# A change to a kernel

A Trainium2 kernel in raw Bass. Each change is traced through the code before it is run; then its result is given, and at the end why.

## The inputs

From the reference program:

~~~python
kernel_name = 'mk_perceiver_d1_seqx_r4_20a85d'
~~~

The reference program's inputs, by name, type and shape:

~~~text
x: float32 [8, 64, 256]
ctx_768: float32 [8, 1601, 192]
mask_BxS2_bk0: bool [8, 1601]
L0_xattn_ln_x_g: float32 [192]
L0_xattn_ln_x_b: float32 [192]
L0_xattn_ln_l_g: float32 [256]
L0_xattn_ln_l_b: float32 [256]
L0_xattn_qn_g: float32 [64]
L0_xattn_kn_g: float32 [64]
L0_xattn_Wq: float32 [256, 256]
L0_xattn_Wkv: float32 [512, 192]
L0_xattn_Wlkv: float32 [512, 256]
L0_xattn_Wo: float32 [256, 256]
L0_xattn_bo: float32 [256]
L0_attn_mu0: float32 [256]
L0_attn_W_x0: float32 [160, 256]
L0_attn_W_x2: float32 [256, 160]
L0_attn_x_bias: float32 [5, 256]
L0_attn_W_r: float32 [128, 256]
L0_attn_W_w1: float32 [64, 256]
L0_attn_W_w2: float32 [128, 64]
L0_attn_b_w2: float32 [128]
L0_attn_W_k: float32 [128, 256]
L0_attn_W_v: float32 [256, 256]
L0_attn_W_g: float32 [256, 256]
L0_attn_bonus: float32 [4, 32]
L0_attn_gn_weight: float32 [256]
L0_attn_gn_bias: float32 [256]
L0_attn_W_o: float32 [256, 256]
L0_ffn_gate_w: float32 [16, 256]
L0_ffn_e_bias: float32 [16]
L0_ffn_gate_proj: float32 [16, 128, 256]
L0_ffn_up_proj: float32 [16, 128, 256]
L0_ffn_down_proj: float32 [16, 256, 128]
L0_ffn_shared_gate_w: float32 [128, 256]
L0_ffn_shared_up_w: float32 [128, 256]
L0_ffn_shared_down_w: float32 [256, 128]
~~~

## The kernel

This version passes the check below. Parts that the changes do not touch are left out, as marked.

~~~python
from contextlib import ExitStack
import numpy as np
import concourse.bass as bass
from concourse import mybir
F32 = mybir.dt.float32
BF16 = mybir.dt.bfloat16
U8 = mybir.dt.uint8
I32 = mybir.dt.int32
ALU = mybir.AluOpType
ACT = mybir.ActivationFunctionType
AX = mybir.AxisListType
P = 128
B, T, D = 8, 64, 256
S, DC = 1601, 192
H, DH = 4, 64
NT = B * T // P
HALF = DC // 2
W = HALF + 1
FULL = S // P
TAIL = S - FULL * P
NG = (FULL + 1) // 2 + 1
KEYS = S + T
NPAIR = H // 2
CH = 512
NCH = -(-KEYS // CH)
STEPS = NPAIR * NCH
NE, INTER, TOPK, TOPG, NGRP = 16, 128, 4, 2, 4
LEVELS = 6
LN_EPS = 1e-5
MASKED = -1e30
ARENA = 33600
NXH = 3
def constants():
    i = np.arange(P)
    same = i[:, None] // T == i[None, :] // T
    u, pos = i[:, None], i[None, :]
    sums = np.zeros((P, LEVELS, P), np.float32)
    pick = np.zeros((P, LEVELS, T), np.int32)
    for lv in range(LEVELS):
        m = 1 << lv
        right = (pos // m) % 2 == 1
        sums[:, lv] = same & (u // m == pos // m) & np.where(right, u < pos, u > pos)
        s, t = (i % T)[:, None], np.arange(T)[None, :]
        pick[:, lv] = (s // (2 * m) == t // (2 * m)) & ((s // m) % 2 == 0) & ((t // m) % 2 == 1)
    e = np.arange(NE)
    return {
        "c_ident": np.eye(P, dtype=np.float32),
        "c_sums": sums,
        "c_pick": pick,
        "c_head": (i[:, None] // 32 == np.arange(4)[None, :]).astype(np.float32),
        "c_row": (np.arange(B)[:, None, None] == np.arange(B)[None, :, None]).astype(np.float32) * np.ones((B, B, P), np.float32),
        "c_before": (e[None, :] < e[:, None]).astype(np.float32).reshape(1, NE * NE),
        "c_gbefore": (np.arange(4)[None, :] < np.arange(4)[:, None]).astype(np.float32).reshape(1, 16),
    }
def build(nc, a, out):
    x_dram = a["x"].rearrange("b t d -> (b t) d").rearrange("(i p) d -> p i d", p=P)
    out_dram = out.rearrange("b t d -> (b t) d").rearrange("(i p) d -> p i d", p=P)
    with ExitStack() as ctx:
        def sb(name, shape, dt=F32):
            return ctx.enter_context(nc.sbuf_tensor(name, shape, dt))
        def sem(name):
            return ctx.enter_context(nc.semaphore(name))
        ps = [ctx.enter_context(nc.psum_tensor(f"bank{i}", [P, 512], F32)) for i in range(8)]
        score_bank, k_bank, tx_bank, tp_bank, y_bank = ps[0:4], ps[4], ps[5], ps[6], ps[7]
        arena = sb("arena", [P, ARENA])
        def carve(at, *shapes):
            views = []
            for shape in shapes:
                n = int(np.prod(shape[1:]))
                v = arena[0:shape[0], at:at + n]
                if len(shape) == 3:
                    v = v.rearrange("p (a b) -> p a b", a=shape[1])
                if len(shape) == 4:
                    v = v.rearrange("p (a b c) -> p a b c", a=shape[1], b=shape[2])
                views.append(v)
                at += n
            assert at <= ARENA, at
            return (*views, at)
        ident = sb("ident", [P, P])
        sums = sb("sums", [P, LEVELS, P])
# ... lines 81 to 83 left out
        before = sb("before", [P, NE * NE])
# ... lines 85 to 97 left out
        bo = sb("bo", [1, D])
        wx0 = sb("wx0", [P, 2, 160])
        wx2a = sb("wx2a", [P, D])
        wx2b = sb("wx2b", [32, D])
        wr = sb("wr", [P, 2, 128])
        wk = sb("wk", [P, 2, 128])
        ww1 = sb("ww1", [P, 2, 64])
        ww2 = sb("ww2", [65, 128])
        wv = sb("wv", [P, 2, D])
        wg = sb("wg", [P, 2, D])
        wo2 = sb("wo2", [P, 2, D])
        gnw = sb("gnw", [P, D])
        gnb = sb("gnb", [P, D])
        gatew = sb("gatew", [P, 2, NE])
        ebias = sb("ebias", [P, NE])
        mask_bias = sb("mask_bias", [B, KEYS], BF16)
        X = sb("X", [P, NT, D])
        big = sb("big", [P, NT, D])
        st = sb("st", [P, NT, 6])
        mv = sb("mv", [P, NT, 2])
        rs = sb("rs", [P, NT])
        xT = sb("xT", [P, 2, B * T])
        qkss = sb("qkss", [P, 2 * NT * H])
        qkr = sb("qkr", [P, 2 * NT * H])
        oT = sb("oT", [P, NPAIR, B * T])
        *cx, at = carve(0, *[(P, FULL + 1, DC)] * 2)
        *xh, at = carve(at, *[(P, FULL + 1, 2 * W)] * NXH)
        at_kT1 = at + NPAIR * S
        *kT, at = carve(at, *[(P, NPAIR, S)] * 2)
        *pr, at = carve(at, *[(P, KEYS)] * 2)
        *pT, at = carve(at, *[(P, 4, P)] * 2)
        *xhT, at = carve(at, *[(W, 2, 256)] * 2)
        *kn, at = carve(at, *[(P, 512)] * 2)
        xn, wkv_raw, rowsel_f, _ = carve(at_kT1, (P, NT, D), (HALF, 2, 2 * D), (B, B, P))
        mask_in, _ = carve(at_kT1 - NPAIR * S, (B, S))
        mask_in = mask_in.bitcast(I32)
        ksq, qk, qb, klT, vlat, at = carve(at, (P, 512), (P, 2, NT, D), (P, B * NPAIR, P), (P, NPAIR, B * T), (T, B, D))
        cst = sb("cst", [P, 2, 2, 6])
        cmv = sb("cmv", [P, 2, 2, 2])
        crs = sb("crs", [P, 2, 2])
        kss = sb("kss", [P, 2, 8])
        kr = sb("kr", [P, 2, 8])
        mx = sb("mx", [P, 2, NCH])
        nm = sb("nm", [P, 2])
        ls = sb("ls", [P, 2, NCH])
        lsum = sb("lsum", [P, 2])
        rl = sb("rl", [P, 2])
        plat = sb("plat", [P, T])
        plT = sb("plT", [T, P])
        ysb = sb("ysb", [P, 2 * W])
        yT = sb("yT", [W, 2, P])
        eg, eu, ed, at = carve(0, (P, NE + 1, 2 * INTER), (P, NE + 1, 2 * INTER), (P, NE + 1, D))
        eg = eg.rearrange("p e (c i) -> p e c i", c=2)
        eu = eu.rearrange("p e (c i) -> p e c i", c=2)
        *mixed, at_mixed = carve(at, *[(P, 2, B * T)] * 5)
        sil0, sil1, inter0, inter1, at_pw = carve(at, *[(P, B * T)] * 4)
        sil, inter = [sil0, sil1], [inter0, inter1]
        pw, _ = carve(at_pw, (P, 2, NT * NE * NE))
        pw = [pw[:, k].rearrange("p (i a b) -> p i a b", i=NT, a=NE) for k in range(2)]
        *tmix, at = carve(at_mixed, *[(P, B * T)] * 2)
        delta, xpa, rT, rkT, ew, vn, sg, ex, ruk, aT, on, acc, at = carve(
            at, (P, 2, B * T), (P, B * T), (P, B * T), (P, B * T), (P, NT, 128), (P, NT, D), (P, NT, D), (P, LEVELS, B * T),
            (P, B * T), (P, NT, H * T), (P, NT, D), (P, NT, D))
        aT = aT.rearrange("p i (h t) -> p i h t", h=H)
        xpb = sb("xpb", [32, B * T])
        wt = sb("wt", [65, B * T])
        dcoef = sb("dcoef", [P, NT, 4])
        hs = sb("hs", [P, 4, NT * H])
        fe = sb("fe", [P, 12, NT, NE])
        fg = sb("fg", [P, 8, NT, NGRP])
        gw = sb("gw", [P, 3, NT, 16])
        x_in = sem("x_in"); setup_in = sem("setup_in"); mixer_in = sem("mixer_in"); expert_in = sem("expert_in")
        ctx_in = [sem(f"ctx_in{i}") for i in range(2)]
        stored = sem("stored")
        pool_const = sem("pool_const"); mask_ready = sem("mask_ready")
        ln_stats = sem("ln_stats"); ln_aggr = sem("ln_aggr"); ln_rstd = sem("ln_rstd"); ln_out = sem("ln_out")
        tok_T = sem("tok_T"); tok_T_evac = sem("tok_T_evac")
        wkv_bias = sem("wkv_bias"); wkv_ready = sem("wkv_ready")
        lat_mm = sem("lat_mm"); lat_evac = sem("lat_evac")
        vlat_mm = sem("vlat_mm"); vlat_evac = sem("vlat_evac")
        lat_sq = sem("lat_sq"); lat_ss = sem("lat_ss"); lat_r = sem("lat_r"); lat_n = sem("lat_n")
        lat_nT = sem("lat_nT"); lat_nT_evac = sem("lat_nT_evac");
        cstat = sem("cstat"); caggr = sem("caggr"); crstd = sem("crstd"); xh_ready = sem("xh_ready")
        xhT_mm = sem("xhT_mm"); xhT_evac = sem("xhT_evac")
        k_mm = sem("k_mm"); k_sq = sem("k_sq"); k_ss = sem("k_ss"); k_r = sem("k_r"); k_n = sem("k_n")
        kT_mm = sem("kT_mm"); kT_evac = sem("kT_evac")
        score_mm = sem("score_mm"); chunk_max = sem("chunk_max"); row_max = sem("row_max")
        exp_done = sem("exp_done"); row_sum = sem("row_sum"); row_inv = sem("row_inv"); plat_ready = sem("plat_ready")
        pT_mm = sem("pT_mm"); pT_evac = sem("pT_evac"); y_mm = sem("y_mm"); y_evac = sem("y_evac")
        yT_mm = sem("yT_mm"); yT_evac = sem("yT_evac"); o_mm = sem("o_mm"); o_evac = sem("o_evac")
        res_mm = sem("res_mm"); res_add = sem("res_add")
        d_ready = sem("d_ready"); xx_ready = sem("xx_ready"); xp_mm = sem("xp_mm"); xp_act = sem("xp_act")
        mu_mm = sem("mu_mm"); mu_use = sem("mu_use"); mixed_ready = sem("mixed_ready")
        r_mm = sem("r_mm"); r_evac = sem("r_evac"); kk_mm = sem("kk_mm"); kk_evac = sem("kk_evac")
        w1_mm = sem("w1_mm"); w1_act = sem("w1_act"); w2_mm = sem("w2_mm"); w2_act = sem("w2_act")
        v_mm = sem("v_mm"); v_evac = sem("v_evac"); g_mm = sem("g_mm"); g_act = sem("g_act")
        e_mm = sem("e_mm"); e_act = sem("e_act"); ruk_ready = sem("ruk_ready"); dc_mm = sem("dc_mm")
        level_ready = sem("level_ready"); a_zero = sem("a_zero"); a_mm = sem("a_mm"); a_pick = sem("a_pick")
        av_mm = sem("av_mm"); vec = sem("vec"); o_cent = sem("o_cent"); o_sq = sem("o_sq")
        gn_var = sem("gn_var"); gn_r = sem("gn_r"); o_gated = sem("o_gated"); oT2_mm = sem("oT2_mm"); oT2_evac = sem("oT2_evac")
        gate_mm = sem("gate_mm"); gate_exp = sem("gate_exp"); comb_ready = sem("comb_ready")
        gu_mm = sem("gu_mm"); silu = sem("silu"); inter_ready = sem("inter_ready"); down_mm = sem("down_mm"); acc_done = sem("acc_done")
        pool_tick = sem("pool_tick"); vec_tick = sem("vec_tick")
        def rows(t):
            return P if t < FULL else TAIL
        def tiles(g):
            return [2 * g, 2 * g + 1] if 2 * g + 1 < FULL else [2 * g]
        groups = B * NG
        chunks = B * STEPS
        steps = (B + 1) * (STEPS) + STEPS + 0
        def group_of(u):
            b, k = divmod(u, STEPS)
            return b * NG + k if b < B and k < NG else None
        def chunk_of(u):
            m = u - STEPS
            return m if 0 <= m < chunks else None
        def lag(u, n):
            return chunk_of(u - n) if u >= n else None
        def span(c):
            return c * CH, min(KEYS, (c + 1) * CH)
        def key_tiles(c):
            return [(t, t * P, t * P + rows(t)) for t in range(4 * c, min(4 * c + 4, FULL + 1))]
        block = ctx.enter_context(nc.Block())
        def kn_sq(i):
            return pr[i // 2][:, (i % 2) * 512:(i % 2 + 1) * 512]
# ... lines 223 to 274 left out
        SETUP = 8 * 16
        MIXER = 22 * 16
        EXPERT = 6 * 16
        @block.gpsimd
        def _(pool):
            tick = [0]
            def then(ins):
                tick[0] += 1
                ins.then_inc(pool_tick, 1)
                pool.wait_ge(pool_tick, tick[0])
# ... lines 285 to 293 left out
            def rstd(n):
                pool.wait_ge(ln_aggr, n + 1)
                then(pool.tensor_scalar(rs[:], mv[:, :, 1], LN_EPS, None, ALU.add))
                pool.tensor_tensor(rs[:], rs[:], neg_half[:, 0:NT], ALU.pow).then_inc(ln_rstd, 1)
            def group_rstd(n):
                pool.wait_ge(caggr, n + 1)
                k, r = len(tiles(n % NG)), rows(tiles(n % NG)[0])
                then(pool.tensor_scalar(crs[0:r, n % 2, 0:k], cmv[0:r, n % 2, 0:k, 1], LN_EPS, None, ALU.add))
                pool.tensor_tensor(crs[0:r, n % 2, 0:k], crs[0:r, n % 2, 0:k], neg_half[0:r, 0:k], ALU.pow).then_inc(crstd, 1)
# ... lines 303 to 310 left out
            pool.wait_ge(lat_ss, 2 * NT)
            then(pool.tensor_scalar(qkr[:], qkss[:], 1.0 / DH, 1e-16, ALU.mult, ALU.max))
            pool.tensor_tensor(qkr[:], qkr[:], neg_half[:, 0:2 * NT * H], ALU.pow).then_inc(lat_r, 1)
            for u in range(steps):
                n = group_of(u)
                if n is None:
                    continue
                if n + 2 < groups:
                    group_rstd(n + 2)
                pool.wait_ge(k_ss, n + 1)
                k, r = 4 * len(tiles(n % NG)), rows(tiles(n % NG)[0])
                then(pool.tensor_scalar(kr[0:r, n % 2, 0:k], kss[0:r, n % 2, 0:k], 1.0 / DH, 1e-16, ALU.mult, ALU.max))
                pool.tensor_tensor(kr[0:r, n % 2, 0:k], kr[0:r, n % 2, 0:k], neg_half[0:r, 0:k], ALU.pow).then_inc(k_r, 1)
            rstd(2)
            pool.wait_ge(gn_var, 1)
            then(pool.tensor_scalar(hs[:, 2, :], hs[:, 1, :], 1.0 / DH, LN_EPS, ALU.mult, ALU.add))
            pool.tensor_tensor(hs[:, 2, :], hs[:, 2, :], neg_half[:, 0:NT * H], ALU.pow).then_inc(gn_r, 1)
            rstd(3)
        @block.tensor
        def _(pe):
            def mm(out_, l, r, start=True, stop=True):
                return nc.tensor.matmul(out_, l, r, start=start, stop=stop)
            pe.wait_ge(setup_in, SETUP)
            for c in range(2):
                last = mm(ps[6][0:1, :], lnx_b[:, c:c + 1], wkv_raw[:, c, :], c == 0, c == 1)
            last.then_inc(wkv_bias, 1)
            pe.wait_ge(ln_out, 2 * NT)
            for i in range(NT):
                for c in range(2):
                    last = nc.tensor.transpose(ps[c][:, i * P:(i + 1) * P], big[:, i, c * P:(c + 1) * P], ident[:])
            last.then_inc(tok_T, 1)
            pe.wait_ge(tok_T_evac, 2)
            for i in range(NT):
                for c in range(2):
                    mm(ps[2 + i][:, 0:D], xT[:, c, i * P:(i + 1) * P], wq[:, c, :], c == 0, c == 1)
                for c in range(2):
                    last = mm(ps[2 + i][:, D:2 * D], xT[:, c, i * P:(i + 1) * P], wlkv[:, c, 0:D], c == 0, c == 1)
                last.then_inc(lat_mm, 1)
            for b in range(B):
                bank = ps[(0, 1, 6, 7)[b // 2]]
                if b // 2 == 2:
                    pe.wait_ge(wkv_ready, 1)
                for c in range(2):
                    last = mm(bank[0:T, (b % 2) * D:(b % 2 + 1) * D], xT[:, c, b * T:(b + 1) * T], wlkv[:, c, D:2 * D], c == 0, c == 1)
                last.then_inc(vlat_mm, 1)
            pe.wait_ge(lat_n, 2)
            pe.wait_ge(lat_ss, 2 * NT)
            for j in range(2):
                for pair in range(NPAIR):
                    for i in range(NT):
                        last = nc.tensor.transpose(ps[2 + 2 * j + pair][:, i * P:(i + 1) * P], qk[:, j, i, pair * P:(pair + 1) * P], ident[:])
                    last.then_inc(lat_nT, 1)
            pe.wait_ge(lat_nT_evac, 1)
            pe.wait_ge(vlat_evac, 4)
            pe.wait_ge(wkv_ready, 1)
            pe.wait_ge(mask_ready, 2)
            def turn_context(n):
                b, g = divmod(n, NG)
                pe.wait_ge(xh_ready, n + 1)
                if n >= 2:
                    pe.wait_ge(kT_evac, n - 1)
                for i, t in enumerate(tiles(g)):
                    for c in range(2):
                        last = nc.tensor.transpose(tx_bank[0:W, c * 256 + i * P:c * 256 + i * P + rows(t)],
                                                   xh[b % NXH][0:rows(t), t, c * W:(c + 1) * W], ident[0:rows(t), 0:rows(t)])
                last.then_inc(xhT_mm, 1)
            def keys(n):
                g = n % NG
                pe.wait_ge(xhT_evac, n + 1)
                if n >= 1:
                    pe.wait_ge(k_n, n)
                for i, t in enumerate(tiles(g)):
                    for c in range(2):
                        k = W - c
                        last = mm(k_bank[0:rows(t), i * D:(i + 1) * D], xhT[n % 2][0:k, c, i * P:i * P + rows(t)], wkv[0:k, c, 0:D], c == 0, c == 1)
                last.then_inc(k_mm, 1)
            def turn_keys(n):
                g = n % NG
                pe.wait_ge(k_n, n + 1)
                if n + 1 < groups:
                    pe.wait_ge(xhT_evac, n + 2)
                for i, t in enumerate(tiles(g)):
                    for pair in range(NPAIR):
                        last = nc.tensor.transpose(tx_bank[:, pair * 256 + i * P:pair * 256 + i * P + rows(t)],
                                                   kn[n % 2][0:rows(t), i * D + pair * P:i * D + (pair + 1) * P], ident[0:rows(t), 0:rows(t)])
                last.then_inc(kT_mm, 1)
            def scores(m):
                b, k = divmod(m, STEPS)
                pair, c = divmod(k, NCH)
                lo, hi = span(c)
                if m >= NCH:
                    pe.wait_ge(exp_done, m - NCH + 1)
                pe.wait_ge(kT_evac, b * NG + min(2 * c + 2, NG))
                bank = score_bank[c][:, 0:hi - lo]
                mm(bank, rowsel[:, b, :], mask_bias[:, lo:hi], True, False)
                q = qb[:, b * NPAIR + pair, :]
                if hi <= S:
                    last = mm(bank, q, kT[b % 2][:, pair, lo:hi], False, True)
                else:
                    mm(bank[:, 0:S - lo], q, kT[b % 2][:, pair, lo:S], False, False)
                    last = mm(bank[:, S - lo:hi - lo], q, klT[:, pair, b * T:(b + 1) * T], False, True)
                last.then_inc(score_mm, 1)
            def turn_probs(m):
                c = m % NCH
                j = m // NCH
                pe.wait_ge(exp_done, m + 1)
                if m >= 1:
                    pe.wait_ge(pT_evac, m)
                for i, (t, lo, hi) in enumerate(key_tiles(c)):
                    last = nc.tensor.transpose(tp_bank[0:hi - lo, i * P:(i + 1) * P], pr[j % 2][:, lo:hi], ident[:])
                if c == NCH - 1:
                    pe.wait_ge(plat_ready, j + 1)
                    last = nc.tensor.transpose(tp_bank[0:T, P:2 * P], plat[:], ident[:])
                last.then_inc(pT_mm, 1)
            def context_sum(m):
                b = m // STEPS
                c = m % NCH
                j = m // NCH
                pe.wait_ge(pT_evac, m + 1)
                if c == 0 and j >= 1:
                    pe.wait_ge(y_evac, j)
                for i, (t, lo, hi) in enumerate(key_tiles(c)):
                    last = mm(y_bank[:, 0:2 * W - 1], pT[m % 2][0:hi - lo, i, :], xh[b % NXH][0:hi - lo, t, 0:2 * W - 1], t == 0, t == FULL)
                if c == NCH - 1:
                    last.then_inc(y_mm, 1)
            def turn_sum(j):
                pe.wait_ge(y_evac, j + 1)
                pe.wait_ge(pT_evac, NCH * (j + 1) + (1 if NCH * (j + 1) < chunks else 0))
                nc.tensor.transpose(tp_bank[0:W, 0:P], ysb[:, 0:W], ident[:])
                nc.tensor.transpose(tp_bank[0:HALF, P:2 * P], ysb[:, W:2 * W - 1], ident[:]).then_inc(yT_mm, 1)
            def head_out(j):
                b, pair = divmod(j, NPAIR)
                pe.wait_ge(yT_evac, 2 * (j + 1))
                if NCH * (j + 1) + 1 < chunks:
                    pe.wait_ge(pT_evac, NCH * (j + 1) + 2)
                bank = tp_bank[:, 0:P]
                cols = slice(D + pair * P, D + (pair + 1) * P)
                mm(bank, wkv[0:W, 0, cols], yT[0:W, 0, :], True, False)
                mm(bank, wkv[0:HALF, 1, cols], yT[0:HALF, 1, :], False, False)
                mm(bank, vlat[:, b, pair * P:(pair + 1) * P], plT[:], False, True).then_inc(o_mm, 1)
            turn_context(0)
            for u in range(steps):
                n, m = group_of(u), chunk_of(u)
                prev = group_of(u - 1) if u else None
                if prev is not None:
                    turn_keys(prev)
                if n is not None:
                    keys(n)
                    if n + 1 < groups:
                        turn_context(n + 1)
                m6, m7 = lag(u, 6), lag(u, 7)
                if m6 is not None and m6 % NCH == NCH - 1:
                    turn_sum(m6 // NCH)
                if m7 is not None and m7 % NCH == NCH - 1:
                    head_out(m7 // NCH)
                if m is not None:
                    scores(m)
                if m6 is not None and m6 % NCH == NCH - 1:
                    pe.wait_ge(yT_evac, 2 * (m6 // NCH + 1))
                if m7 is not None and m7 % NCH == NCH - 1:
                    pe.wait_ge(o_evac, 2 * (m7 // NCH + 1))
                if lag(u, 4) is not None:
                    turn_probs(lag(u, 4))
                if lag(u, 5) is not None:
                    context_sum(lag(u, 5))
            pe.wait_ge(o_evac, 2 * NPAIR * B)
            pe.wait_ge(mixer_in, MIXER)
            for i in range(NT):
                for c in range(NPAIR):
                    mm(ps[i][:, 0:D], oT[:, c, i * P:(i + 1) * P], wo[:, c, :], c == 0, False)
                mm(ps[i][:, 0:D], ones_row[:], bo[:], False, True).then_inc(res_mm, 1)
            def turn_tokens(n, src):
                pe.wait_ge(ln_out, NT * n)
                for i in range(NT):
                    for c in range(2):
                        last = nc.tensor.transpose(ps[4 + c][:, i * P:(i + 1) * P], src[:, i, c * P:(c + 1) * P], ident[:])
                last.then_inc(tok_T, 1)
# ... lines 488 to 495 left out
            def rates(i):
                for c in range(2):
                    s = 2 * i + c
                    if s >= 4:
                        pe.wait_ge(mu_use, s - 3)
                    if i < 4:
                        l, r = wx2a[32 * i:32 * i + 32, c * P:(c + 1) * P], xpa[32 * i:32 * i + 32, :]
                    else:
                        l, r = wx2b[:, c * P:(c + 1) * P], xpb[:]
                    nc.tensor.matmul(ps[s % 4][:], l, r, start=True, stop=True, tile_position=(32 * (i % 4), 0)).then_inc(mu_mm, 1)
# ... lines 506 to 596 left out
            def down(e):
                pe.wait_ge(inter_ready, e + 1)
                for i in range(NT):
                    if e >= 2 and i % 2 == 0:
                        pe.wait_ge(acc_done, (e - 2) * NT + i + 2)
                    last = mm(ps[4 + 2 * (e % 2) + i // 2][:, (i % 2) * D:(i % 2 + 1) * D], inter[e % 2][:, i * P:(i + 1) * P], ed[:, e, :])
                    if i % 2:
                        last.then_inc(down_mm, 1)
# ... lines 605 to 614 left out
        @block.scalar
        def _(act):
            A = nc.scalar.activation
            act.wait_ge(setup_in, SETUP)
            act.wait_ge(tok_T, 1)
            for c in range(2):
                A(xT[:, c, :], ps[c][:], ACT.Identity, bias=lnl_b[:, c:c + 1], scale=lnl_g[:, c:c + 1]).then_inc(tok_T_evac, 1)
            for i in range(NT):
                act.wait_ge(lat_mm, i + 1)
                A(kn_sq(i), ps[2 + i][:], ACT.Square).then_inc(lat_sq, 1)
            for j in range(4):
                act.wait_ge(vlat_mm, 2 * j + 2)
                A(vlat[:, 2 * j:2 * j + 2, :], ps[(0, 1, 6, 7)[j]][0:T, :], ACT.Copy).then_inc(vlat_evac, 1)
            act.wait_ge(lat_nT, 4)
            act.wait_ge(pool_const, 1)
            act.wait_ge(lat_r, 1)
            for pair in range(NPAIR):
                for h in range(2):
                    part = slice(h * DH, (h + 1) * DH)
                    A(qb[part, pair::NPAIR, h * T:(h + 1) * T], ps[2 + pair][part, :].rearrange("p (b t) -> p b t", b=B), ACT.Copy,
                      scale=qkg[part, 0:1])
                last = A(klT[:, pair, :], ps[4 + pair][:], ACT.Copy)
            last.then_inc(lat_nT_evac, 1)
            def evac_context(n):
                act.wait_ge(xhT_mm, n + 1)
                k = 256 if n % NG < NG - 1 else TAIL
                A(xhT[n % 2][:, :, 0:k], tx_bank[0:W, :].rearrange("p (c k) -> p c k", c=2)[:, :, 0:k], ACT.Copy).then_inc(xhT_evac, 1)
            def square_keys(n):
                act.wait_ge(k_mm, n + 1)
                if n >= 1:
                    act.wait_ge(k_ss, n)
                r, k = rows(tiles(n % NG)[0]), D * len(tiles(n % NG))
                A(ksq[0:r, 0:k], k_bank[0:r, 0:k], ACT.Square).then_inc(k_sq, 1)
            def evac_keys(n):
                b, g = divmod(n, NG)
                act.wait_ge(kT_mm, n + 1)
                k = 256 if g < NG - 1 else TAIL
                A(kT[b % 2][:, :, 256 * g:256 * g + k], tx_bank[:].rearrange("p (c k) -> p c k", c=2)[:, :, 0:k], ACT.Copy).then_inc(kT_evac, 1)
            def exponentials(m):
                j, c = divmod(m, NCH)
                act.wait_ge(row_max, j + 1)
                lo, hi = span(c)
                A(pr[j % 2][:, lo:hi], score_bank[c][:, 0:hi - lo], ACT.Exp, bias=nm[:, j % 2:j % 2 + 1], accum_out=ls[:, j % 2, c:c + 1]).then_inc(exp_done, 1)
            evac_context(0)
            for u in range(steps):
                n = group_of(u)
                prev = group_of(u - 1) if u else None
                if prev is not None:
                    evac_keys(prev)
                m4 = lag(u, 4)
                if m4 is not None and m4 % NCH < NCH - 1:
                    exponentials(m4)
                    if m4 % NCH == NCH - 2:
                        exponentials(m4 + 1)
                if n is not None:
                    square_keys(n)
                    if n + 1 < groups:
                        evac_context(n + 1)
                m6, m7 = lag(u, 6), lag(u, 7)
                if m6 is not None and m6 % NCH == NCH - 1:
                    j = m6 // NCH
                    act.wait_ge(yT_mm, j + 1)
                    A(yT[:, 0, :], tp_bank[0:W, 0:P], ACT.Copy).then_inc(yT_evac, 1)
                    A(yT[0:HALF, 1, :], tp_bank[0:HALF, P:2 * P], ACT.Copy).then_inc(yT_evac, 1)
                if m7 is not None and m7 % NCH == NCH - 1:
                    j = m7 // NCH
                    b, pair = divmod(j, NPAIR)
                    act.wait_ge(o_mm, j + 1)
                    for h in range(2):
                        part = slice(h * DH, (h + 1) * DH)
                        A(oT[part, pair, b * T:(b + 1) * T], tp_bank[part, h * T:(h + 1) * T], ACT.Copy).then_inc(o_evac, 1)
            act.wait_ge(mixer_in, MIXER)
            act.wait_ge(tok_T, 2)
            for c in range(2):
                A(xT[:, c, :], ps[4 + c][:], ACT.Copy).then_inc(tok_T_evac, 1)
            act.wait_ge(xp_mm, 1)
            A(xpa[:], ps[6][:], ACT.Tanh).then_inc(xp_act, 1)
            A(xpb[:], ps[7][0:32, :], ACT.Tanh).then_inc(xp_act, 1)
            act.wait_ge(r_mm, 1)
            A(rT[:], ps[4][:], ACT.Copy).then_inc(r_evac, 1)
            act.wait_ge(w1_mm, 1)
            A(wt[0:64, :], ps[5][0:64, :], ACT.Tanh).then_inc(w1_act, 1)
            act.wait_ge(kk_mm, 1)
            A(rkT[:], ps[6][:], ACT.Copy).then_inc(kk_evac, 1)
            act.wait_ge(w2_mm, 1)
            A(ew[:], ps[7][:], ACT.Exp).then_inc(w2_act, 1)
            for j in range(2):
                act.wait_ge(v_mm, j + 1)
                A(vn[:, 2 * j:2 * j + 2, :], ps[j][:], ACT.Copy).then_inc(v_evac, 1)
            for s in range(2 * NT):
                i, half = divmod(s, 2)
# ... lines 706 to 713 left out
            for c in range(2):
                A(delta[:, c, :], ps[c][:], ACT.Copy).then_inc(oT2_evac, 1)
            act.wait_ge(tok_T, 3)
            for c in range(2):
                A(xT[:, c, :], ps[4 + c][:], ACT.Copy).then_inc(tok_T_evac, 1)
            act.wait_ge(gate_mm, 1)
            A(fe[:, 0], ps[6][:, 0:NT * NE], ACT.Exp, scale=-1.0).then_inc(gate_exp, 1)
# ... lines 721 to 726 left out
        def _(dve):
            V = nc.vector
            tick = [0]
            def then(ins):
                tick[0] += 1
                ins.then_inc(vec_tick, 1)
                dve.wait_ge(vec_tick, tick[0])
            def norm_tokens(n, src, dst):
                for i in range(NT):
                    V.bn_stats(st[:, i, :], src[:, i, :]).then_inc(ln_stats, 1)
                dve.wait_ge(ln_stats, NT * (n + 1))
                for i in range(NT):
                    last = V.bn_aggr(mv[:, i, :], st[:, i, :])
                last.then_inc(ln_aggr, 1)
                dve.wait_ge(ln_rstd, n + 1)
                for i in range(NT):
                    V.tensor_scalar(dst[:, i, :], src[:, i, :], mv[:, i, 0:1], rs[:, i:i + 1], ALU.subtract, ALU.mult).then_inc(ln_out, 1)
# ... lines 744 to 748 left out
            for c in range(2):
                V.tensor_scalar(wkv[0:HALF, c, :], wkv_raw[:, c, :], lnx_g[:, c:c + 1], None, ALU.mult)
            V.scalar_tensor_tensor(qkg[:], qg[:], DH ** -0.5, kg[:], ALU.mult, ALU.mult)
            dve.wait_ge(wkv_bias, 1)
            V.tensor_copy(wkv[HALF:W, 0, :], ps[6][0:1, :]).then_inc(wkv_ready, 1)
            def group_stats(n):
                b, g = divmod(n, NG)
                if g == 0:
                    dve.wait_ge(ctx_in[b % 2], 32 * (b // 2 + 1))
                for i, t in enumerate(tiles(g)):
                    last = V.bn_stats(cst[0:rows(t), n % 2, i, :], cx[b % 2][0:rows(t), t, :])
                last.then_inc(cstat, 1)
                dve.wait_ge(cstat, n + 1)
                for i, t in enumerate(tiles(g)):
                    last = V.bn_aggr(cmv[0:rows(t), n % 2, i, :], cst[0:rows(t), n % 2, i, :])
                last.then_inc(caggr, 1)
            def normalise(n):
                b, g = divmod(n, NG)
                dve.wait_ge(crstd, n + 1)
                for i, t in enumerate(tiles(g)):
                    r = rows(t)
                    last = V.tensor_scalar(xh[b % NXH][0:r, t, :].rearrange("p (c w) -> p c w", c=2)[:, :, 0:HALF],
                                           cx[b % 2][0:r, t, :].rearrange("p (c w) -> p c w", c=2),
                                           cmv[0:r, n % 2, i, 0:1], crs[0:r, n % 2, i:i + 1], ALU.subtract, ALU.mult)
                last.then_inc(xh_ready, 1)
            dve.wait_ge(pool_const, 1)
            group_stats(0)
            group_stats(1)
            for i in range(NT):
                dve.wait_ge(lat_sq, i + 1)
                sq = kn_sq(i).rearrange("p (j h d) -> p j h d", j=2, h=H)
                for j in range(2):
                    V.tensor_reduce(qkss[:, (j * NT + i) * H:(j * NT + i + 1) * H], sq[:, j], AX.X, ALU.add).then_inc(lat_ss, 1)
            normalise(0)
            normalise(1)
            dve.wait_ge(lat_r, 1)
            for i in range(NT):
                for j in range(2):
                    last = V.tensor_tensor(qk[:, j, i, :].rearrange("p (h d) -> p h d", h=H), ps[2 + i][:, j * D:(j + 1) * D].rearrange("p (h d) -> p h d", h=H),
                                           qkr[:, (j * NT + i) * H:(j * NT + i + 1) * H].unsqueeze(2).broadcast_to([P, H, DH]), ALU.mult)
                    if i == NT - 1:
                        last.then_inc(lat_n, 1)
            def key_sums(n):
                dve.wait_ge(k_sq, n + 1)
                r, k = rows(tiles(n % NG)[0]), len(tiles(n % NG))
                V.tensor_reduce(kss[0:r, n % 2, 0:4 * k], ksq[0:r, 0:D * k].rearrange("p (h d) -> p h d", d=DH), AX.X, ALU.add).then_inc(k_ss, 1)
            def scale_keys(n):
                dve.wait_ge(k_r, n + 1)
                r, k = rows(tiles(n % NG)[0]), len(tiles(n % NG))
                V.tensor_tensor(kn[n % 2][0:r, 0:D * k].rearrange("p (h d) -> p h d", d=DH), k_bank[0:r, 0:D * k].rearrange("p (h d) -> p h d", d=DH),
                                kr[0:r, n % 2, 0:4 * k].unsqueeze(2).broadcast_to([r, 4 * k, DH]), ALU.mult).then_inc(k_n, 1)
            def maxima(m):
                j, c = divmod(m, NCH)
                lo, hi = span(c)
                dve.wait_ge(score_mm, m + 1)
                V.tensor_reduce(mx[:, j % 2, c:c + 1], score_bank[c][:, 0:hi - lo], AX.X, ALU.max).then_inc(chunk_max, 1)
                if c == NCH - 1:
                    dve.wait_ge(chunk_max, m + 1)
                    V.tensor_reduce(nm[:, j % 2:j % 2 + 1], mx[:, j % 2, :], AX.X, ALU.max, negate=True).then_inc(row_max, 1)
            def latent_probs(j):
                dve.wait_ge(exp_done, NCH * (j + 1))
                V.tensor_reduce(lsum[:, j % 2:j % 2 + 1], ls[:, j % 2, :], AX.X, ALU.add).then_inc(row_sum, 1)
                dve.wait_ge(row_sum, j + 1)
                V.reciprocal(rl[:, j % 2:j % 2 + 1], lsum[:, j % 2:j % 2 + 1]).then_inc(row_inv, 1)
                dve.wait_ge(row_inv, j + 1)
                V.tensor_scalar(plat[:], pr[j % 2][:, S:KEYS], rl[:, j % 2:j % 2 + 1], None, ALU.mult).then_inc(plat_ready, 1)
            def evac_probs(m):
                j, c = divmod(m, NCH)
                dve.wait_ge(pT_mm, m + 1)
                if c < NCH - 1:
                    V.tensor_copy(pT[m % 2][:].rearrange("p i q -> p (i q)"), tp_bank[:]).then_inc(pT_evac, 1)
                else:
                    V.tensor_copy(plT[:], tp_bank[0:T, P:2 * P])
                    V.tensor_copy(pT[m % 2][0:TAIL, 0, :], tp_bank[0:TAIL, 0:P]).then_inc(pT_evac, 1)
            def evac_sum(j):
                dve.wait_ge(y_mm, j + 1)
                V.tensor_scalar(ysb[:, 0:2 * W - 1], y_bank[:, 0:2 * W - 1], rl[:, j % 2:j % 2 + 1], None, ALU.mult).then_inc(y_evac, 1)
            for u in range(steps):
                n, m = group_of(u), chunk_of(u)
                m4, m5 = lag(u, 4), lag(u, 5)
                if n is not None:
                    if n + 2 < groups:
                        group_stats(n + 2)
                    key_sums(n)
                    if n + 2 < groups:
                        normalise(n + 2)
                if m4 is not None and m4 % NCH == NCH - 1:
                    latent_probs(m4 // NCH)
                if n is not None:
                    scale_keys(n)
                if m is not None:
                    maxima(m)
                if m4 is not None:
                    evac_probs(m4)
                if m5 is not None and m5 % NCH == NCH - 1:
                    evac_sum(m5 // NCH)
            for i in range(NT):
                dve.wait_ge(res_mm, i + 1)
                V.tensor_tensor(X[:, i, :], X[:, i, :], ps[i][:, 0:D], ALU.add).then_inc(res_add, 1)
            dve.wait_ge(res_add, NT)
            norm_tokens(2, X, big)
            for c in range(2):
                dve.wait_ge(tok_T_evac, 3 + c)
                xv = xT[:, c, :].rearrange("p (b t) -> p b t", b=B)
                dv = delta[:, c, :].rearrange("p (b t) -> p b t", b=B)
                V.tensor_tensor(dv[:, :, 1:T], xv[:, :, 0:T - 1], xv[:, :, 1:T], ALU.subtract)
                V.tensor_scalar(dv[:, :, 0:1], xv[:, :, 0:1], -1.0, None, ALU.mult).then_inc(d_ready, 1)
            dve.wait_ge(mixer_in, MIXER)
            for c in range(2):
                dve.wait_ge(d_ready, c + 1)
                V.scalar_tensor_tensor(mixed[0][:, c, :], delta[:, c, :], mu0[:, c:c + 1], xT[:, c, :], ALU.mult, ALU.add).then_inc(xx_ready, 1)
            for i in range(5):
                for c in range(2):
                    s = 2 * i + c
                    dve.wait_ge(mu_mm, s + 1)
                    V.scalar_tensor_tensor(tmix[s % 2][:], ps[s % 4][:], xbias[:, c, i:i + 1], delta[:, c, :], ALU.add, ALU.mult).then_inc(mu_use, 1)
                    dve.wait_ge(mu_use, s + 1)
                    V.tensor_tensor(mixed[i][:, c, :], tmix[s % 2][:], xT[:, c, :], ALU.add).then_inc(mixed_ready, 1)
            V.memset(aT[:], 0.0).then_inc(a_zero, 1)
            dve.wait_ge(r_evac, 1)
            dve.wait_ge(kk_evac, 1)
            V.scalar_tensor_tensor(ruk[:], rT[:], bonus[:, 0:1], rkT[:], ALU.mult, ALU.mult).then_inc(ruk_ready, 1)
            dve.wait_ge(e_act, 2 * NT)
# ... lines 872 to 890 left out
            hv = lambda t_: t_[:].rearrange("p i (h d) -> p (i h) d", h=H)
            then(V.tensor_tensor(hv(on), hv(vn), dcoef[:].rearrange("p i h -> p (i h)").unsqueeze(2).broadcast_to([P, NT * H, DH]), ALU.mult))
            dve.wait_ge(av_mm, NT)
            for i in range(NT):
# ... lines 895 to 898 left out
            then(V.tensor_reduce(hs[:, 0, :], hv(on), AX.X, ALU.add))
            then(V.tensor_scalar(hs[:, 3, :], hs[:, 0, :], 1.0 / DH, None, ALU.mult))
            V.tensor_tensor(hv(on), hv(on), hs[:, 3, :].unsqueeze(2).broadcast_to([P, NT * H, DH]), ALU.subtract).then_inc(o_cent, 1)
            dve.wait_ge(o_sq, 1)
            V.tensor_reduce(hs[:, 1, :], hv(big), AX.X, ALU.add).then_inc(gn_var, 1)
            dve.wait_ge(gn_r, 1)
            then(V.tensor_tensor(hv(on), hv(on), hs[:, 2, :].unsqueeze(2).broadcast_to([P, NT * H, DH]), ALU.mult))
            then(V.tensor_tensor(on[:], on[:], gnw[:].unsqueeze(1).broadcast_to([P, NT, D]), ALU.mult))
            then(V.tensor_tensor(on[:], on[:], gnb[:].unsqueeze(1).broadcast_to([P, NT, D]), ALU.add))
# ... lines 908 to 914 left out
            F = lambda k: fe[:, k]
# ... lines 916 to 921 left out
            G = lambda k: fg[:, k].rearrange("p i g -> p (i g)").unsqueeze(2)
            V.tensor_tensor(G(0), q4[:, :, 0:1], q4[:, :, 1:2], ALU.max)
            V.tensor_tensor(G(1), q4[:, :, 0:1], q4[:, :, 1:2], ALU.min)
            V.tensor_tensor(G(2), q4[:, :, 2:3], q4[:, :, 3:4], ALU.max)
            then(V.tensor_tensor(G(3), q4[:, :, 2:3], q4[:, :, 3:4], ALU.min))
            V.tensor_tensor(G(4), G(0), G(2), ALU.max)
            V.tensor_tensor(G(5), G(0), G(2), ALU.min)
            then(V.tensor_tensor(G(6), G(1), G(3), ALU.max))
            then(V.tensor_tensor(G(5), G(5), G(6), ALU.max))
            then(V.tensor_tensor(G(7), G(4), G(5), ALU.add))
            def ranks(src, n, table, w_, dst):
                other = src.unsqueeze(2).broadcast_to([P, NT, n, n])
                own = src.unsqueeze(3).broadcast_to([P, NT, n, n])
                V.tensor_tensor(w_[0], other, own, ALU.is_gt)
                then(V.tensor_tensor(w_[1], other, own, ALU.is_equal))
                m_ = lambda k: w_[k].rearrange("p i a b -> p i (a b)")
                then(V.tensor_tensor(m_(1), m_(1), table.unsqueeze(1).broadcast_to([P, NT, n * n]), ALU.mult))
                then(V.tensor_tensor(m_(1), m_(1), m_(0), ALU.add))
                then(V.tensor_reduce(dst, w_[1].rearrange("p i a b -> p (i a) b"), AX.X, ALU.add))
# ... lines 941 to 951 left out
            def gated(e):
                dve.wait_ge(silu, e + 1)
                dve.wait_ge(gu_mm, 2 * e + 2)
                if e >= 2:
                    dve.wait_ge(down_mm, 2 * (e - 1))
                V.tensor_tensor(inter[e % 2][:], sil[e % 2][:], ps[2 * (e % 2) + 1][:], ALU.mult).then_inc(inter_ready, 1)
            def accumulate(e):
                for i in range(NT):
                    dve.wait_ge(down_mm, 2 * e + i // 2 + 1)
                    if e >= 1:
                        dve.wait_ge(acc_done, NT * (e - 1) + i + 1)
                    y = ps[4 + 2 * (e % 2) + i // 2][:, (i % 2) * D:(i % 2 + 1) * D]
                    if e < NE:
                        V.scalar_tensor_tensor(acc[:, i, :], y, fe[:, 7, i, e:e + 1], acc[:, i, :], ALU.mult, ALU.add).then_inc(acc_done, 1)
                    else:
                        V.tensor_tensor(acc[:, i, :], acc[:, i, :], y, ALU.add).then_inc(acc_done, 1)
            for e in range(NE + 1):
# ... lines 969 to 972 left out
def kernel(**inputs):
# ... lines 974 to 996 left out
    aps = {k: nc.dram_tensor(f"in_{k}", v.shape, mybir.dt.from_np(v.dtype), kind="ExternalInput").ap() for k, v in arrays.items()}
    out = nc.dram_tensor("out_0", (B, T, D), F32, kind="ExternalOutput").ap()
# ... lines 999 to 1002 left out
~~~

## The check

Each version is built for the chip and then run in the instruction-level simulator with its race detector on. The run must end, and the outputs must be finite and agree with the reference within bounds. A version can fail by a data race, a semaphore race, a deadlock, NaN or inf, wrong values, a read of memory that it has not written, or a refusal by the build. The simulator fills memory that was never written with NaN and refuses most reads of bytes that still belong to an earlier tile.

## Change 1, to the kernel above

~~~diff
--- before.py
+++ after.py
@@ -28,7 +28,7 @@
 LEVELS = 6
 LN_EPS = 1e-5
 MASKED = -1e30
-ARENA = 33600
+ARENA = 34600
 NXH = 3
 def constants():
     i = np.arange(P)
@@ -128,6 +128,7 @@
         *pT, at = carve(at, *[(P, 4, P)] * 2)
         *xhT, at = carve(at, *[(W, 2, 256)] * 2)
         *kn, at = carve(at, *[(P, 512)] * 2)
+        *kraw, at = carve(at, *[(P, 512)] * 2)
         xn, wkv_raw, rowsel_f, _ = carve(at_kT1, (P, NT, D), (HALF, 2, 2 * D), (B, B, P))
         mask_in, _ = carve(at_kT1 - NPAIR * S, (B, S))
         mask_in = mask_in.bitcast(I32)
@@ -179,7 +180,7 @@
         lat_nT = sem("lat_nT"); lat_nT_evac = sem("lat_nT_evac");
         cstat = sem("cstat"); caggr = sem("caggr"); crstd = sem("crstd"); xh_ready = sem("xh_ready")
         xhT_mm = sem("xhT_mm"); xhT_evac = sem("xhT_evac")
-        k_mm = sem("k_mm"); k_sq = sem("k_sq"); k_ss = sem("k_ss"); k_r = sem("k_r"); k_n = sem("k_n")
+        k_mm = sem("k_mm"); k_sq = sem("k_sq"); k_evac = sem("k_evac"); k_ss = sem("k_ss"); k_r = sem("k_r"); k_n = sem("k_n")
         kT_mm = sem("kT_mm"); kT_evac = sem("kT_evac")
         score_mm = sem("score_mm"); chunk_max = sem("chunk_max"); row_max = sem("row_max")
         exp_done = sem("exp_done"); row_sum = sem("row_sum"); row_inv = sem("row_inv"); plat_ready = sem("plat_ready")
@@ -364,11 +365,13 @@
             pe.wait_ge(vlat_evac, 4)
             pe.wait_ge(wkv_ready, 1)
             pe.wait_ge(mask_ready, 2)
+            turned, keys_turned = [0], [0]
             def turn_context(n):
                 b, g = divmod(n, NG)
                 pe.wait_ge(xh_ready, n + 1)
-                if n >= 2:
-                    pe.wait_ge(kT_evac, n - 1)
+                if keys_turned[0]:
+                    pe.wait_ge(kT_evac, keys_turned[0])
+                turned[0] = n + 1
                 for i, t in enumerate(tiles(g)):
                     for c in range(2):
                         last = nc.tensor.transpose(tx_bank[0:W, c * 256 + i * P:c * 256 + i * P + rows(t)],
@@ -378,7 +381,7 @@
                 g = n % NG
                 pe.wait_ge(xhT_evac, n + 1)
                 if n >= 1:
-                    pe.wait_ge(k_n, n)
+                    pe.wait_ge(k_evac, n)
                 for i, t in enumerate(tiles(g)):
                     for c in range(2):
                         k = W - c
@@ -387,13 +390,13 @@
             def turn_keys(n):
                 g = n % NG
                 pe.wait_ge(k_n, n + 1)
-                if n + 1 < groups:
-                    pe.wait_ge(xhT_evac, n + 2)
+                pe.wait_ge(xhT_evac, min(turned[0], groups))
                 for i, t in enumerate(tiles(g)):
                     for pair in range(NPAIR):
                         last = nc.tensor.transpose(tx_bank[:, pair * 256 + i * P:pair * 256 + i * P + rows(t)],
                                                    kn[n % 2][0:rows(t), i * D + pair * P:i * D + (pair + 1) * P], ident[0:rows(t), 0:rows(t)])
                 last.then_inc(kT_mm, 1)
+                keys_turned[0] = n + 1
             def scores(m):
                 b, k = divmod(m, STEPS)
                 pair, c = divmod(k, NCH)
@@ -451,7 +454,7 @@
             turn_context(0)
             for u in range(steps):
                 n, m = group_of(u), chunk_of(u)
-                prev = group_of(u - 1) if u else None
+                prev = group_of(u - 2) if u >= 2 else None
                 if prev is not None:
                     turn_keys(prev)
                 if n is not None:
@@ -645,6 +648,9 @@
                     act.wait_ge(k_ss, n)
                 r, k = rows(tiles(n % NG)[0]), D * len(tiles(n % NG))
                 A(ksq[0:r, 0:k], k_bank[0:r, 0:k], ACT.Square).then_inc(k_sq, 1)
+                if n >= 2:
+                    act.wait_ge(k_n, n - 1)
+                A(kraw[n % 2][0:r, 0:k], k_bank[0:r, 0:k], ACT.Copy).then_inc(k_evac, 1)
             def evac_keys(n):
                 b, g = divmod(n, NG)
                 act.wait_ge(kT_mm, n + 1)
@@ -658,7 +664,7 @@
             evac_context(0)
             for u in range(steps):
                 n = group_of(u)
-                prev = group_of(u - 1) if u else None
+                prev = group_of(u - 2) if u >= 2 else None
                 if prev is not None:
                     evac_keys(prev)
                 m4 = lag(u, 4)
@@ -794,8 +800,11 @@
                 V.tensor_reduce(kss[0:r, n % 2, 0:4 * k], ksq[0:r, 0:D * k].rearrange("p (h d) -> p h d", d=DH), AX.X, ALU.add).then_inc(k_ss, 1)
             def scale_keys(n):
                 dve.wait_ge(k_r, n + 1)
+                dve.wait_ge(k_evac, n + 1)
+                if n >= 2:
+                    dve.wait_ge(kT_mm, n - 1)
                 r, k = rows(tiles(n % NG)[0]), len(tiles(n % NG))
-                V.tensor_tensor(kn[n % 2][0:r, 0:D * k].rearrange("p (h d) -> p h d", d=DH), k_bank[0:r, 0:D * k].rearrange("p (h d) -> p h d", d=DH),
+                V.tensor_tensor(kn[n % 2][0:r, 0:D * k].rearrange("p (h d) -> p h d", d=DH), kraw[n % 2][0:r, 0:D * k].rearrange("p (h d) -> p h d", d=DH),
                                 kr[0:r, n % 2, 0:4 * k].unsqueeze(2).broadcast_to([r, 4 * k, DH]), ALU.mult).then_inc(k_n, 1)
             def maxima(m):
                 j, c = divmod(m, NCH)
@@ -826,16 +835,17 @@
             for u in range(steps):
                 n, m = group_of(u), chunk_of(u)
                 m4, m5 = lag(u, 4), lag(u, 5)
+                prev = group_of(u - 1) if u else None
+                if n is not None and n + 2 < groups:
+                    group_stats(n + 2)
+                if prev is not None:
+                    scale_keys(prev)
                 if n is not None:
-                    if n + 2 < groups:
-                        group_stats(n + 2)
                     key_sums(n)
                     if n + 2 < groups:
                         normalise(n + 2)
                 if m4 is not None and m4 % NCH == NCH - 1:
                     latent_probs(m4 // NCH)
-                if n is not None:
-                    scale_keys(n)
                 if m is not None:
                     maxima(m)
                 if m4 is not None:
~~~

### Trace

1. The diff, in order.
- `ARENA` goes from 33600 to 34600, and two `kraw` buffers of [P, 512] are carved after `kn`, which moves `ksq`, `qk`, `qb`, `klT` and `vlat` up.
- A semaphore `k_evac` is added.
- `turn_context` waits on `kT_evac` through a build-time counter `keys_turned`, and records `turned`.
- `keys(n)` waits on `k_evac` instead of `k_n` before it rewrites `k_bank`.
- `turn_keys` waits `xhT_evac >= min(turned, groups)` and sets `keys_turned`.
- The PE and ACT loops turn and evacuate the group of step u-2 instead of u-1.
- `square_keys` adds an ACT copy of `k_bank` to `kraw[n % 2]`, behind `k_n >= n-1`.
- `scale_keys` waits for `k_evac` and `kT_mm`, and reads `kraw`.
- The DVE loop runs `scale_keys` one step later, before `key_sums`.

2. Constants: FULL = 12, TAIL = 65, NG = 7, KEYS = 1665, NCH = 4, STEPS = 8, groups = 56, steps = 80. `group_of(u)` is None wherever u % 8 = 7 and from u = 64 on.

3. Arena sum in floats: cx 4992, xh 7566 (12558), kT 6404 (18962), pr 3330 (22292), pT 1024, xhT 1024, kn 1024 (25364), kraw 1024 (26388), ksq 512, qk 2048, qb 2048, klT 1024, vlat 2048 (34068). That is at most 34600, so the assert holds. The setup overlays start at 15760 and end at 18832, clear of `kraw`. The arena is 138400 bytes per partition, and the printed separate tensors add about 52 KB. Some declarations are left out, so the total cannot be formed exactly. The visible part leaves about 22 KB of the 208 KiB that the Trainium skill's SBUF page calls usable.

4. Is `kraw` legal and written before it is read? ACT copies PSUM to SBUF in fp32. `scale_keys(n)` has `dve.wait_ge(k_evac, n + 1)`, and the rows and columns `[0:r, 0:D*k]` match on both sides. The rewrite for n+2 waits `k_n >= n+1`, which is the increment of `scale_keys(n)`. Both conditions hold.

5. `k_bank`: does `keys(n)` overwrite something still being read? It waits `k_evac >= n`, raised by the copy of group n-1. The Square of that group precedes the copy on ACT, whose queue is strict FIFO, so its read precedes. DVE no longer reads the bank. Closed by `pe.wait_ge(k_evac, n)`.

6. `kn[n % 2]`: the DVE write for n follows `kT_mm >= n-1`, raised by `turn_keys(n-2)`. For n = 2 this is `kT_mm >= 1`, from `turn_keys(0)`. The buffer is free by then.

7. `kss`, `kr` and `ksq`. `scale_keys(n-1)` at DVE step n precedes `key_sums(n)`. Pool writes `kr[n % 2]` for n+2 only after `k_ss >= n+3`, which DVE raises after `scale_keys(n)`. `ksq` keeps `act.wait_ge(k_ss, n)`. `kss[n % 2]` is rewritten after `scale_keys(n+1)` has seen `k_r >= n+2`, so Pool's read of group n is over.

8. Is there a cycle? At step 2:
- PE `turn_keys(0)` needs `k_n >= 1` (DVE step 1) and `xhT_evac >= 3` (ACT step 1).
- ACT `square_keys(2)` needs `k_n >= 1`.
- DVE `scale_keys(2)` at step 3 needs `kT_mm >= 1` from PE step 2.
- `turn_context(3)` needs `kT_evac >= 1`, which ACT step 2 gives before its `square_keys(2)`.

At u = 8, `scores(0)` needs `kT_evac >= 2`, already reachable. At u = 11, `scores(3)` needs 7, and group 6 is turned at u = 8. No cycle appears.

9. `kT[b % 2]`: the first write for batch b+2 follows `turn_keys` at u = 8(b+2)+2, while the last scores of batch b are issued at u = 8b+15. Matmuls complete in program order by the Trainium skill's TensorE page, so `kT_mm` covers those reads.

10. `tx_bank` is shared by two kinds of transpose, with ACT reading each result. First trips on PE: tc(0); u=0 keys(0), tc(1); u=1 keys(1), tc(2); u=2 tk(0), keys(2), tc(3). Before tc(1) and tc(2), `keys` has waited `xhT_evac >= 1` and `>= 2`. Before tk(0), `turned[0]` is 3, so the wait is `xhT_evac >= 3`. Before tc(3), `keys_turned[0]` is 1, so the wait is `kT_evac >= 1`. The alternation protects the bank here.

11. Does the alternation hold at the hole, u = 7? At u = 6 PE runs tk(4), keys(6), tc(7), so `turned[0]` = 8. At u = 7, `group_of(5)` = 5 gives tk(5), and n is None, so there is no `turn_context`. At u = 8, `group_of(6)` = 6 gives tk(6) first. Thus tk(5) and tk(6) write `tx_bank` with no `turn_context` between them.

12. What does tk(6) wait for? `pe.wait_ge(k_n, 7)` and `pe.wait_ge(xhT_evac, 8)`. The second was already met before tk(5), since `turned[0]` is still 8. `turn_keys` has no wait on `kT_evac`, and the wait `keys_turned` feeds sits only in `turn_context`.

13. Could `k_n >= 7` imply that `evac_keys(5)` has read the bank? `scale_keys(6)` on DVE at u = 7 needs `k_r >= 7`, `k_evac >= 7` and `kT_mm >= 5`. The `k_evac` value comes from `square_keys(6)` on ACT at u = 6, while `evac_keys(5)` is on ACT at u = 7, after it. Pool's step 6 needs `caggr` and `k_ss`, both from DVE step 6. None of these depends on `kT_evac >= 6`.

14. Could other PE work at u = 7 order it? `chunk_of(7)` is None and every lag is None, so nothing stands between. Before the change, tk(6) came after tc(7), which waited `kT_evac >= 6`, and tk(6) then waited for tc(7)'s evacuation. That chain is gone at the hole.

15. Do the accesses overlap? `evac_keys(5)` reads all 128 partitions of `tx_bank`, columns 0:256 of both halves. tk(6) writes columns 0:65 of both halves on all 128 partitions. It is the same bank and the same bytes: an ACT read against a TensorE write with no order. The Trainium skill's PSUM page makes two engines on one bank and quadrant at once a collision. The pattern recurs at u = 15 and 16, where `scores(7)` and `turn_probs(3)` wait only on `exp_done` up to 4; ACT raises that before its `evac_keys(12)`.

16. Weighing: buffers, arena and progress trace clean. The missing order between `evac_keys(5)` and `turn_keys(6)` exists on every schedule as an absent edge, whatever the timing, and a race detector looks for exactly that. Wrong K values would only be a later consequence. The forecast is a data race on `tx_bank` at the end of the first batch.

Verdict before the run: it fails with a data race (chance of passing: 4 in 100).

### Result

The version failed with a data race.

~~~text
PsumBankConflict: PSUM bank conflict (core 0): PE WRITE(bank5) and the earlier Activation READ(bank5) both use PSUM bank 5, partitions 0-31, and nothing orders them: the earlier instruction is Activation instruction #44 and engine PE is only synchronized with Activation instructions through #43.
Prior Instruction I-3421 : ACT Activation wait:S[kT_mm]>=6 out=[dt.float32@arena_set+13838:[[34600, 128], [1601, 2], [1, 256]]] in=[dt.float32@bank5_set:[[512, 128], [1, 512]], 0, 1, 0] func=ActivationFunctionType.Copy  update:S[kT_evac]++1
Current Instruction I-807 :  PE Matmult wait:S[xhT_evac]>=8 out=[dt.float32@bank5_set:[[512, 128], [1, 65]]] in=[dt.float32@ident_set:[[128, 65], [1, 65]], dt.float32@arena_set+24340:[[34600, 65], [1, 128]]] start_tensor_calc=True stop_tensor_calc=True is_transpose=True tile_size=(128, 128) tile_position=(0, 0) 
~~~

## Trying a fix

Steps 11 to 15 found this: the message's Activation read, raising `kT_evac` after `kT_mm>=6`, is `evac_keys(5)`; the PE write behind `xhT_evac>=8`, 65 columns, is `turn_keys(6)`. Bank 5 is `tx_bank`. `turn_keys` must itself wait for the preceding evacuation, also for groups 53 to 55.

~~~diff
--- before.py
+++ after.py
@@ -392,4 +392,6 @@
                 pe.wait_ge(k_n, n + 1)
                 pe.wait_ge(xhT_evac, min(turned[0], groups))
+                if keys_turned[0]:
+                    pe.wait_ge(kT_evac, keys_turned[0])
                 for i, t in enumerate(tiles(g)):
                     for pair in range(NPAIR):
~~~

`turn_keys(6)` now waits for `kT_evac >= 6`, raised by `evac_keys(5)` at ACT step 7, which needs only `turn_keys(5)` and earlier work, so no cycle appears. The same wait covers u = 15 and 16 and groups 53, 54 and 55, turned consecutively at the end. No space or semaphore is added. The other buffers trace clean; left-out code and a fault hidden behind this one remain the risk. Chance of passing: 88 in 100.

The patched version passed the check.

The pass confirms that no unordered pair remains on `tx_bank` or on the new buffers in the checked run; it was not run on a chip. The wait cures the fault. It matters at the last group of each batch, such as 6, 13 and 55; elsewhere an intervening `turn_context` already supplies it, except for group 54. That turn also has no `turn_context` before it, but it was ordered already: `turn_probs(50)` at u = 62 waits `exp_done >= 51`, which ACT raises after `evac_keys(53)`. So of groups 53 to 55 only 55 needed the new wait. PE gives up only running ahead of that evacuation, while the `kraw` copy and the later turn stay.

## Why change 1 failed

The deciding rule is on the PSUM page cited in step 15: accesses by two engines to one bank and quadrant must be ordered. In the kernel before the change, `turn_context(7)` stood between the two turns and waited `kT_evac >= 6`. That page says a colliding read returns wrong data with status 1004, so a chip is exposed whenever the two overlap; not run.

The trace in hindsight. The forecast was right. Steps 11 to 13 decided it: at u = 7 no `turn_context` separates tk(5) from tk(6), and nothing that `k_n >= 7` waits on covers `kT_evac` 6.

Step 3 is false: "The setup overlays start at 15760". `mask_in` is carved at `at_kT1 - NPAIR * S` = 12558 and ends at 14159; it is still clear of `kraw`, which starts at 25364.

Step 15 is false: "wait only on `exp_done` up to 4". `scores(7)` also waits `kT_evac >= 7`, and `turn_probs(3)` waits `pT_evac >= 3` and `plat_ready >= 1`; `context_sum(2)`, which also runs on PE at u = 15, waits `pT_evac >= 3`. None reaches the `kT_evac >= 13` needed, so its recurrence claim stands by the code, though the failing run stopped before showing it.

The pass of the patched version agrees that the missing order on `tx_bank` was the fault. Step 3's space total rested partly on left-out declarations; the build accepted it.

To carry over. When a pipeline stage is delayed by a step and its bank guard sits in another stage, trace the steps where that other stage is skipped. Check that, between two consecutive uses of the bank by the delayed stage, some wait, direct or through other work, still orders the evacuation before the second use.
